# A change to a kernel

A Trainium2 kernel in raw Bass. Each change is traced through the code before it is run; then its result is given, and at the end why.

## The inputs

From the reference program:

~~~python
kernel_name = 'mk_hybrid_d1_jaxref_r4_d22c1f'
~~~

The reference program's inputs, by name, type and shape:

~~~text
L0_attn_a_x: float32 [4, 2048, 256]
L0_attn_a_W_q: float32 [256, 256]
L0_attn_a_W_k: float32 [256, 256]
L0_attn_a_W_v: float32 [256, 256]
L0_attn_a_W_o: float32 [256, 256]
L0_attn_a_b_o: float32 [256]
L0_attn_b_time_decay: float32 [256]
L0_attn_b_time_mix_k: float32 [256]
L0_attn_b_time_mix_v: float32 [256]
L0_attn_b_time_mix_r: float32 [256]
L0_attn_b_Wk: float32 [256, 256]
L0_attn_b_Wv: float32 [256, 256]
L0_attn_b_Wr: float32 [256, 256]
L0_attn_b_Wo: float32 [256, 256]
L0_ffn_W_exp: float32 [256, 1024]
L0_ffn_b_exp: float32 [1024]
L0_ffn_up_weights: float32 [10, 512, 2, 2]
L0_ffn_up_bias: float32 [1024]
L0_ffn_down_weights: float32 [10, 512, 2, 2]
L0_ffn_W_con: float32 [1024, 256]
L0_ffn_b_con: float32 [256]
L0_ffn_down_bias: float32 [256]
~~~

## The kernel

This version passes the check below. Parts that the changes do not touch are left out, as marked.

~~~python
from contextlib import ExitStack
import concourse.bass as bass
from concourse import mybir
F32 = mybir.dt.float32
BF16 = mybir.dt.bfloat16
F32R = mybir.dt.float32r
ALU = mybir.AluOpType
ACT = mybir.ActivationFunctionType
AX = mybir.AxisListType
P = 128
BATCH, SEQ, D = 4, 2048, 256
HEADS, HD = 16, 16
# ... lines 13 to 15 left out
HT = HID // P
# ... lines 17 to 37 left out
class Steps:
    LEAD = 46
    LATE = 4
    RING = 3
# ... lines 42 to 44 left out
    def __init__(self):
# ... lines 46 to 52 left out
        for g in range(GROUPS):
            self.first[g] = len(self.tiles)
            for kb in range(4 * g + 1):
# ... lines 56 to 61 left out
                self.add("pv", last + self.LATE, (g, kind, kb, last - 1, rounds, masked))
# ... lines 63 to 68 left out
            self.add("pv", last + self.LATE, (g, "wedge", 4 * g + 1, last - 1, rounds, masked))
# ... lines 70 to 74 left out
            self.add("pv", c + self.LATE, (g, "corner", 4 * g + 2, c, rounds, masked))
            rounds += 1
            self.add("o_copy", c + self.LATE, (g, rounds))
            self.add("ctx_store", c + 5, (g,))
            self.add("inv_store", c + 16, (g,))
        self.n = len(self.tiles)
        self.rounds = rounds
        self.masked = masked
        self.peaks = []
        for g in range(GROUPS):
            for p in range(2):
                for qb in range(TT):
                    for j in range(g):
                        self.peaks.append(("full", g, p, qb, j))
            for p in range(2):
                self.peaks.append(("whole", g, p, 3, g))
            for p in range(2):
                self.peaks.append(("mixed", g, p, 0, g))
            self.peaks.append(("halves", g, 0, 1, g))
            s = len(self.peaks) - 1 - self.LEAD
            self.add("shift_max", s + 1, (g, len(self.peaks)))
            self.add("shift_turn", s + 4, (g,))
            self.add("shift_send", s + 4, (g,))
            assert s + 16 <= self.first[g]
        assert len(self.peaks) == self.n and self.n % 4 == 0
        for i in range(self.PIECES):
            self.add("load", self.PIECE_AT * (i + 1) - self.n, (i,))
        self.add("values", 3 - self.n, ())
        self.banks = 2 * self.n
        self.lap = -(-2 * self.banks // self.RING) * self.RING
    def add(self, kind, step, what):
        self.plan.setdefault(kind, []).append((step, what))
    def due(self, kind, step, u, before=True, after=True):
        for rel in (-1, 0, 1):
            if (rel < 0 and not before) or (rel > 0 and not after):
                continue
            for s, what in self.plan[kind]:
                if s == step - rel * self.n:
                    yield (u + rel, rel) + what
    def peak_due(self, step, u, after=True):
        j = step + self.LEAD
        if j < self.n:
            yield u, 0, j
        elif after:
            yield u + 1, 1, j - self.n
    def place(self, z, s, par):
        return (self.banks * z + 2 * s + par) % self.RING
    def freed(self, u, z, s, par):
        i = self.banks * z + 2 * s + par
        at = i - self.RING + 1
        if i < self.RING:
            back = self.lap + i - self.RING
            while back >= 2 * self.banks:
                back -= self.RING
            at = back + 1 - 2 * self.banks
        return self.banks * (u - z) + at
ST = Steps()
def wait(eng, sem, value):
    if isinstance(value, int) and value <= 0:
        return
    eng.wait_ge(sem, value)
def apart(eng):
    eng.nop(nofuse=True)
class Shared:
    pass
LOW = 7
HIGH = STAGES - LOW
class Shelf:
    def __init__(self, nc, start, end):
        self.nc, self.at, self.end = nc, start, end
    def __call__(self, name, shape, dtype=F32):
        size = 2 if dtype == BF16 else 4
        for n in shape[1:]:
            size *= n
        here = self.at
        self.at += -(-size // 32) * 32
        assert self.at <= self.end, (name, self.at, self.end)
        return self.nc.alloc_sbuf_tensor_at(name, shape, dtype, offset=here)
def consts_phase(nc, k, w):
    with ExitStack() as ctx:
        shelf = Shelf(nc, k.map.late, k.map.project_early)
# ... lines 156 to 164 stand in the diff
        stage_w = sb("stage_weights", [P, 2, HT, 4 * (P - 1)])
        high_w = sb("high_weights", [P, 2, HIGH, HT // 2, 4])
        paths = sb("paths", [P, 2, HT, 2 * (P - 1)])
        bit = sb("bit", [P, 2, LOW])
        low_down = sb("low_down", [P, HID])
        exp_cols = sb("exp_cols", [P, HT, D + 1])
        up_x = [sb(f"up_x{i}", [P, HT, D + 1]) for i in range(2)]
        down_x = [sb(f"down_x{i}", [P, HT, D + 1]) for i in range(2)]
        scaled = sb("scaled", [P, HT, D + 1])
        up_bias = sb("up_bias_cols", [P, HT])
        square = sb("square_weights", [P, 3, CT, D])
        wo_t = sb("wo_turned", [P, CT, D])
        rows = sb("bias_rows", [1, 3, D])
        up_matrix = sb("up_matrix", [P, CT, HID])
        down_matrix = sb("down_matrix", [P, HT, D])
        bank = ps("c_bank", [P, 8, 512])
        con_loaded = sem("c_con_loaded")
        exp_loaded = sem("c_exp_loaded")
        square_loaded = sem("c_square_loaded")
        rows_loaded = sem("c_rows_loaded")
        small_loaded = sem("c_small_loaded")
        stage_loaded = [[sem(f"c_stage_loaded{i}_{m}") for m in range(LOW)] for i in range(2)]
        bits_made = sem("c_bits_made")
        ident_step = sem("c_ident_step")
# ... lines 189 to 194 stand in the diff
        high_scaled = sem("c_high_scaled")
        high_done = sem("c_high_done")
        turned = sem("c_turned")
        exp_copied = sem("c_exp_copied")
        square_copied = sem("c_square_copied")
        composed = sem("c_composed")
        vo_copied = sem("c_vo_copied")
        applied = sem("c_applied")
        up_copied = sem("c_up_copied")
        down_applied = sem("c_down_applied")
        down_copied = sem("c_down_copied")
        bias_ready = sem("c_bias_ready")
        up_turned = sem("c_up_turned")
        matrix_copied = sem("c_matrix_copied")
        matrix_stored = k.matrix_stored
        block = ctx.enter_context(nc.Block())
        PAIRS = HT // 2
        HIGH_OPS = HIGH * PAIRS * 2
        def pair(stage, n):
            s = 2 ** (stage - LOW)
            a = (n // s) * 2 * s + n % s
            return a, a + s
        def stage_loads(eng, which, weights):
            for m in range(LOW):
                pairs, span = 2 ** m, 2 ** (m + 1)
                src = weights[m].rearrange("(t b k) r c -> b t (k r c)", t=HT, k=pairs)
                at = slice(4 * (pairs - 1), 4 * (2 * pairs - 1))
                if span < P // span:
                    for i in range(span):
                        eng.dma_start(stage_w[i::span, which, :, at], src).then_inc(stage_loaded[which][m], 16)
                else:
                    for b in range(P // span):
                        eng.dma_start(stage_w[b * span:(b + 1) * span, which, :, at],
                                      src[b].unsqueeze(0).broadcast_to([span, HT, 4 * pairs]))\
# ... lines 229 to 234 stand in the diff
            sp.dma_start(down_x[0][:, 0:HT // 2, 0:D], con[0]).then_inc(con_loaded, 16)
            stage_loads(sp, 0, w.up_weights)
            for i, m in enumerate((w.b_o, w.b_con, w.down_bias)):
                sp.dma_start(rows[:, i], m.rearrange("(o n) -> o n", o=1)).then_inc(rows_loaded, 16)
            for i, m in enumerate((w.time_decay, w.time_mix_v, w.time_mix_r)):
                sp.dma_start(k.channel[:, i, :], m.rearrange("(t p) -> p t", p=P),
                             allow_slow_non_contiguous=True).then_inc(small_loaded, 16)
            sp.dma_start(up_bias[:], w.up_bias.rearrange("(t p) -> p t", p=P),
                         allow_slow_non_contiguous=True).then_inc(small_loaded, 16)
            for i, m in enumerate((w.W_q, w.W_k, w.W_v)):
                sp.dma_start(k.w_raw[:, :, i * D:(i + 1) * D], m.rearrange("(t p) n -> p t n", p=P))\
                    .then_inc(k.w_loaded, 16)
            for j in range(2):
                sp.dma_start(k.x_early[:, j], w.x[0, j * BLK:(j + 1) * BLK].rearrange("(j p) c -> p j c", p=P))\
                    .then_inc(k.a_x_loaded[j], 16)
            for t in range(4):
                sp.wait_ge(down_copied, t + 1)
                sp.dma_start(k.down_dram[:, 2 * t:2 * t + 2], down_matrix[:, 2 * t:2 * t + 2]).then_inc(matrix_stored, 16)
            for c in range(CT):
                sp.wait_ge(matrix_copied, c + 1)
                sp.dma_start(k.up_dram[:, c], up_matrix[:, c]).then_inc(matrix_stored, 16)
        @block.gpsimd
        def _(pool):
            pool.memset(k.ident[:], 0.0).then_inc(ident_step, 1)
            pool.wait_ge(ident_step, 1)
            pool.affine_select(out=k.ident[:], in_=k.ident[:], compare_op=ALU.not_equal, fill=1.0, base=0,
                               pattern=[[-1, P]], channel_multiplier=1).then_inc(ident_step, 1)
            pool.memset(k.minus_half[:], -0.5).then_inc(made, 1)
            pool.wait_ge(rows_loaded, 3 * 16)
            pool.tensor_tensor(rows[:, 1], rows[:, 1], rows[:, 2], ALU.add).then_inc(rows_added, 1)
            pool.wait_ge(rows_added, 1)
            pool.partition_broadcast(k.row_bias[:, 0, :], rows[:, 0]).then_inc(made, 1)
            pool.partition_broadcast(k.row_bias[:, 1, :], rows[:, 1]).then_inc(made, 1)
            pool.wait_ge(made, 3)
            for j in range(2):
                k.inverse_std_of_input(pool, 0, j)
        @block.vector
        def _(dve):
            count = [0]
            def high_stages(which, x, stages, base, between=lambda m: None):
                for m, stage in enumerate(stages):
                    src, dst = x[m % 2], x[(m + 1) % 2]
                    for n in range(PAIRS):
                        a, b = pair(stage, n)
                        for r, out in enumerate((a, b)):
                            rc = 2 * r + 1 if which == 0 else 2 + r
                            wide = D + 1 if which == 0 else D
                            dve.wait_ge(high_scaled, base + (m * PAIRS + n) * 2 + r + 1)
                            dve.scalar_tensor_tensor(
                                dst[:, out, 0:wide], src[:, b, 0:wide],
                                high_w[:, which, stage - LOW, n, rc:rc + 1], scaled[:, 2 * n + r, 0:wide],
                                ALU.mult, ALU.add).then_inc(high_done, 1)
                    between(m)
                    dve.wait_ge(high_done, base + (m + 1) * PAIRS * 2)
            def bits():
                for m in range(LOW):
                    v = k.ident[:].rearrange("p (b c s) -> p c b s", c=2, s=2 ** m)
                    for c in range(2):
                        dve.tensor_reduce(bit[:, c, m:m + 1], v[:, c], AX.XY, ALU.max).then_inc(bits_made, 1)
                dve.wait_ge(bits_made, 2 * LOW)
# ... lines 295 to 309 stand in the diff
                        before = paths[:, which, :, pairs - 2:2 * (pairs - 1)]
                        ins = dve.tensor_tensor(out.rearrange("p t (r j) -> p t j r", r=2),
                                                chosen[:, :, 0:2 * pairs].rearrange("p t (j r) -> p t j r", r=2),
                                                before.unsqueeze(3).broadcast_to([P, HT, pairs, 2]), ALU.mult)
                        ins.then_inc(low_step, 1)
                        count[0] += 1
                        dve.wait_ge(low_step, count[0])
                dve.nop(nofuse=True).then_inc(low_stage, 1)
            dve.wait_ge(ident_step, 2)
            bits()
            high_stages(1, down_x, range(STAGES - 1, LOW - 1, -1), 0)
            low_paths(0)
            low_paths(1)
            for j in range(2):
                k.statistics_of_input(dve, 0, j)
            for c in range(CT):
                dve.wait_ge(k.w_high, c + 1)
                dve.tensor_tensor(k.w_half[1][:, c], k.w_raw[:, c], k.w_half[0][:, c], ALU.subtract).then_inc(k.w_low, 1)
            dve.wait_ge(small_loaded, 4 * 16)
            high_stages(0, up_x, range(LOW, STAGES), HIGH_OPS, lambda m: m < 2 and k.norm_of_input(dve, 0, m))
            dve.tensor_tensor(k.hidden_bias[:], up_x[HIGH % 2][:, :, D], up_bias[:], ALU.add).then_inc(bias_ready, 1)
            dve.wait_ge(bias_ready, 1)
        @block.scalar
        def _(act):
            con = w.W_con.rearrange("(h t p) n -> h p t n", h=2, p=P)
            act.dma_start(down_x[0][:, HT // 2:HT, 0:D], con[1]).then_inc(con_loaded, 16)
            for i, m in enumerate((w.up_weights, w.down_weights)):
                for s in range(HIGH):
                    act.dma_start(high_w[:, i, s], m[LOW + s].rearrange("(n p) r c -> p n (r c)", p=P))\
                        .then_inc(con_loaded, 16)
            act.dma_start(exp_rows[:], w.W_exp.rearrange("(t p) n -> p t n", p=P)).then_inc(exp_loaded, 16)
            act.dma_start(exp_cols[:, :, D], w.b_exp.rearrange("(t p) -> p t", p=P),
# ... lines 342 to 347 stand in the diff
                    act.wait_ge(high_done, m * PAIRS * 2)
                for n in range(PAIRS):
                    a, _ = pair(stage, n)
                    for r in range(2):
# ... lines 352 to 362 stand in the diff
                    .then_inc(square_copied, 1)
            act.wait_ge(k.w_loaded, 3 * 16)
            for c in range(CT):
                act.activation(k.w_half[0][:, c], k.w_raw[:, c], ACT.Copy).then_inc(k.w_high, 1)
            act.wait_ge(composed, 1)
            act.activation(k.w_vo[:], bank[:, 6].rearrange("p (a n) -> p a n", a=CT), ACT.Copy).then_inc(vo_copied, 1)
            act.wait_ge(small_loaded, 4 * 16)
            act.activation(k.channel[:, 3, :], k.channel[:, 0, :], ACT.Exp).then_inc(k.setup_done, 1)
            act.wait_ge(k.setup_done, 1)
            act.activation(k.channel[:, 4, :], k.channel[:, 3, :], ACT.Exp, scale=-1.0).then_inc(k.setup_done, 1)
            for t in range(HT):
                act.wait_ge(applied, t + 1)
                act.activation(up_x[0][:, t], bank[:, t, 0:D + 1], ACT.Copy).then_inc(up_copied, 1)
            for m, stage in enumerate(range(LOW, STAGES)):
                act.wait_ge(up_copied, HT)
                if m:
                    act.wait_ge(high_done, HIGH_OPS + m * PAIRS * 2)
                else:
                    act.wait_ge(high_done, HIGH_OPS)
                for n in range(PAIRS):
                    a, _ = pair(stage, n)
                    for r in range(2):
                        act.activation(scaled[:, 2 * n + r], up_x[m % 2][:, a], ACT.Copy,
                                       scale=high_w[:, 0, stage - LOW, n, 2 * r:2 * r + 1]).then_inc(high_scaled, 1)
                if m == 0:
                    act.wait_ge(low_turned, 1)
                    act.activation(low_down[:], bank[:, 0:2].rearrange("p b n -> p (b n)"), ACT.Copy).then_inc(low_copied, 1)
            for t in range(4):
                act.wait_ge(down_applied, t + 1)
                act.activation(down_matrix[:, 2 * t:2 * t + 2], bank[:, t].rearrange("p (t n) -> p t n", n=D),
                               ACT.Copy).then_inc(down_copied, 1)
            for c in range(CT):
                act.wait_ge(up_turned, c + 1)
                act.activation(up_matrix[:, c], bank[:, 4 + 2 * c:6 + 2 * c].rearrange("p b n -> p (b n)"),
                               ACT.Copy).then_inc(matrix_copied, 1)
            act.wait_ge(matrix_copied, CT)
            act.wait_ge(down_copied, 4)
        @block.tensor
        def _(pe):
            pe.wait_ge(ident_step, 2)
            pe.wait_ge(exp_loaded, 2 * 16)
            for t in range(HT):
                for c in range(CT):
                    ins = pe.transpose(bank[:, t // 2, (t % 2) * D + c * P:(t % 2) * D + (c + 1) * P],
                                       exp_rows[:, c, t * P:(t + 1) * P], k.ident[:])
                if t % 4 == 3:
                    ins.then_inc(turned, 1)
            pe.wait_ge(square_loaded, 3 * 16)
            for i in range(2):
                for a in range(CT):
                    for b in range(CT):
                        ins = pe.transpose(bank[:, 4 + i, b * D + a * P:b * D + (a + 1) * P],
                                           square[:, i, a, b * P:(b + 1) * P], k.ident[:])
            ins.then_inc(turned, 1)
            pe.wait_ge(square_copied, 2)
            for h in range(CT):
                for m in range(CT):
                    ins = pe.matmul(bank[:, 6, h * D:(h + 1) * D], square[:, 2, m, h * P:(h + 1) * P],
                                    wo_t[:, m, :], start=(m == 0), stop=(m == CT - 1))
            ins.then_inc(composed, 1)
            pe.wait_ge(low_stage, 1)
            pe.wait_ge(exp_copied, 2)
            pe.wait_ge(vo_copied, 1)
            for t in range(HT):
                pe.matmul(bank[:, t, 0:D + 1], paths[:, 0, t, P - 2:], exp_cols[:, t], start=True, stop=True)\
                    .then_inc(applied, 1)
            pe.wait_ge(low_stage, 2)
            pe.wait_ge(up_copied, HT)
            for t in range(HT):
                ins = pe.transpose(bank[:, t // 4, t % 4 * P:(t % 4 + 1) * P], paths[:, 1, t, P - 2:], k.ident[:])
            ins.then_inc(low_turned, 1)
            pe.wait_ge(low_copied, 1)
            pe.wait_ge(high_done, HIGH_OPS)
            for t in range(HT):
                ins = pe.matmul(bank[:, t // 2, (t % 2) * D:(t % 2 + 1) * D], low_down[:, t * P:(t + 1) * P],
                                down_x[HIGH % 2][:, t, 0:D], start=True, stop=True)
                if t % 2:
                    ins.then_inc(down_applied, 1)
            pe.wait_ge(high_done, 2 * HIGH_OPS)
            for c in range(CT):
# ... lines 443 to 446 left out
def project_phase(nc, k, w):
    with ExitStack() as ctx:
        sb = Shelf(nc, k.map.late + 16 * 1024, k.map.project_early)
        sem = lambda n: ctx.enter_context(nc.semaphore(n))
# ... lines 451 to 517 left out
        def _(pool):
            def masks():
# ... lines 520 to 524 left out
                for par in range(2):
                    for r in range(2):
                        row = r * HALF - par * HALF
                        rows = slice(par * HALF, (par + 1) * HALF)
# ... lines 529 to 573 left out
        def _(act):
            def turn(b, j):
# ... lines 576 to 579 left out
                for c in range(CT):
                    act.activation(xt[0][:, z, c], p_turn[:, c], ACT.Copy).then_inc(xt_done, 1)
            def body(b, j):
# ... lines 583 to 586 left out
                for m in range(2 * CT):
# ... lines 588 to 590 left out
                    act.activation(part[:, z, 0, m], p_qk[:, m], ACT.Copy).then_inc(part1, 1)
                wait(act, v_done, t + 1)
                for g in range(HG):
                    act.activation(
                        k.v_all[:, b * HG + g, TT * j:TT * j + TT, :],
                        p_v[:, :, g * GH * HD:(g + 1) * GH * HD], ACT.Copy).then_inc(v_copied, 1)
# ... lines 597 to 644 left out
def attention_phase(nc, k, w):
    with ExitStack() as ctx:
        sb = Shelf(nc, k.map.attention, k.map.masks)
        ps = lambda n, s, d=F32: ctx.enter_context(nc.psum_tensor(n, s, d))
        sem = lambda n: ctx.enter_context(nc.semaphore(n))
# ... lines 650 to 658 left out
        assert sb.at <= k.map.first_block
# ... lines 660 to 699 left out
        def half(par, n):
            return slice(par * HALF, par * HALF + n)
# ... lines 702 to 705 left out
        def _(sp):
# ... lines 707 to 730 left out
            def step(u, z, s, before, after):
# ... lines 732 to 738 left out
                for v, rel, g in ST.due("shift_send", s, u, before, after):
# ... lines 740 to 742 left out
                    for par in range(2):
                        rows = slice(par * HALF + PROD, par * HALF + ROWS)
                        for p in range(2):
                            at = (2 * par + p) * 8
                            sp.dma_start(q_op[y][rows, p, g * BLK:(g + 1) * BLK]
                                         .rearrange("r (a q) -> r a q", a=TT).bitcast(F32),
                                         shift_turned[at:at + 8].rearrange("c b q -> c (b q)"))\
# ... lines 750 to 767 left out
        def _(pool):
# ... lines 769 to 791 left out
            def step(u, z, s, before, after):
# ... lines 793 to 800 left out
                for v, rel, g, _ in ST.due("shift_max", s, u, before, after):
# ... lines 802 to 805 left out
                    pool.tensor_scalar(big[:], neg_max[:], 4097.0, None, ALU.mult).then_inc(split_step, 1)
# ... lines 807 to 819 left out
        def _(dve):
            def peak(v, j):
# ... lines 822 to 825 left out
                if kind in ("full", "whole"):
                    at = first + (0 if kind == "whole" else key if qb == 0 else 3 + key)
                    dve.tensor_reduce(part_max[:, g, 2 * p:2 * p + 2, at], tile, AX.X, ALU.max)\
# ... lines 829 to 837 left out
            def first_block(s):
# ... lines 839 to 858 left out
                elif s == 44:
                    wait(dve, k.w_ready, 1)
                    wait(dve, k.biased, 1)
                    for a in range(2):
                        ins = dve.tensor_tensor(k.x_mid_first[:, 2 * a:2 * a + 2], p_w[:, 2 * a:2 * a + 2],
                                                k.x_all[:, 0, 2 * a:2 * a + 2], ALU.add)
# ... lines 865 to 871 left out
                elif s == 48:
                    wait(dve, k.rstd_done[1], 1)
                    wait(dve, k.stats_done[1], TT)
                    for a in range(TT):
                        ins = dve.tensor_scalar(k.first_xn[:, a], k.x_mid_first[:, a], k.mean_var[:, 1, a, 0:1],
                                                k.rstd[:, 1, a:a + 1], ALU.subtract, ALU.mult)
# ... lines 878 to 912 left out
        def _(act):
            def step(u, z, s, before, after):
                if 0 <= s < N:
                    i = s + N * z
                    for par in range(2):
# ... lines 918 to 923 left out
                        act.activation(prob[:, i % ST.PBUF, par, :], p_s[:, ST.place(z, s, par)], ACT.Exp, scale=SCALE)\
                            .then_inc(prob_ready, 1)
                for v, rel, g, rounds in ST.due("o_copy", s, u, before, after):
# ... lines 927 to 929 left out
                    act.activation(o_t[:, g % 2], p_o[:], ACT.Copy).then_inc(o_copied, 1)
            units(act, step)
        @block.tensor
        def _(pe):
            def score_bank(u, z, s, par):
# ... lines 935 to 942 left out
                def product(at, p, kb, q0, n):
                    return pe.matmul(out[:, at:at + n], k_op[z][half(par, ROWS), p, kb * P:(kb + 1) * P],
# ... lines 945 to 968 left out
            def peak_bank(v, y, j, par):
                kind, g, p, qb, key = ST.peaks[j]
                bank = p_m[:, j % 2 * 2 + par]
                def product(at, p, qb, key, n, start):
                    q0 = g * BLK + qb * P
                    return pe.matmul(bank[:, at:at + n], q_op[y][half(par, PROD), p, q0:q0 + P],
# ... lines 975 to 987 left out
            def values_product(v, y, g, kind, kb, first, rounds, masked):
# ... lines 989 to 993 left out
                def product(h, kb, q0, slot, at, n, start, stop):
                    return pe.matmul(p_o[32 * h:32 * h + 2 * HD, q0:q0 + n], v_op[y][:, kb, h, :],
                                     prob[:, slot, h % 2, at:at + n], start=start, stop=stop,
# ... lines 997 to 1062 left out
def block_passes(nc, k, w):
    RAW = 4
    with ExitStack() as ctx:
        sb = lambda n, s, d=F32: shelf(f"d_{n}", s, d)
        ps = lambda n, s, d=F32: ctx.enter_context(nc.psum_tensor(f"d_{n}", s, d))
        sem = lambda n: ctx.enter_context(nc.semaphore(f"d_{n}"))
        num, inv = k.num, k.inv_rows
        shelf = Shelf(nc, k.map.attention_early, k.map.attention)
        hidden = [sb(f"hidden{i}", [P, HT, BLK], F32R) for i in range(2)]
        shelf = Shelf(nc, k.map.attention + 8 * 1024, k.map.first_block)
# ... lines 1073 to 1196 left out
        def _(pool):
            inverse_std = lambda i, t: k.inverse_std(pool, i, t)
            def body(first, b, j):
# ... lines 1200 to 1211 left out
                for a in range(TT):
                    ins = pool.tensor_tensor(x_bias[:, z, a], x_mid[z][:, a], k.row_bias[:, 1], ALU.add)
# ... lines 1214 to 1216 left out
        def _(dve):
# ... lines 1218 to 1225 left out
            def norm(i, x, out, t, out_free, out_value):
# ... lines 1227 to 1229 left out
                for a in range(TT):
                    ins = dve.tensor_scalar(out[:, a], x[:, a], mean_var[:, i, a, 0:1], rstd[:, i, a:a + 1],
                                            ALU.subtract, ALU.mult)
                ins.then_inc(xn_done[i], 1)
            def decay_sum(b, j, step):
                t = b * BPS + j
                if step == 0:
# ... lines 1237 to 1242 left out
                    for c in range(CT):
                        dve.tensor_tensor_scan(state[:, c, 1:BLK + 1],
                                               k.channel[:, 4, c:c + 1].broadcast_to([P, BLK]), mix_t[:, c],
                                               state[:, c, 0:1], ALU.mult, ALU.add).then_inc(summed, 1)
# ... lines 1247 to 1251 left out
                else:
# ... lines 1253 to 1255 left out
                    for c in range(CT):
                        ins = dve.scalar_tensor_tensor(out[:, c], diff[:, c], k.channel[:, m, c:c + 1],
                                                       state[:, c, 0:BLK], ALU.mult, ALU.add)
# ... lines 1259 to 1287 left out
            def front(first, b, j):
# ... lines 1289 to 1292 left out
                if first:
                    wait(dve, biased, t + 1)
                    for a in range(2):
                        ins = dve.tensor_tensor(x_mid[z][:, 2 * a:2 * a + 2], p_w[:, 2 * a:2 * a + 2],
                                                resident(t)[:, 2 * a:2 * a + 2], ALU.add)
                    ins.then_inc(w_read, 1)
                    wait(dve, w_read, t + 1)
                else:
                    wait(dve, gate_done, b * BPS + j + 1)
                    for a in range(2):
                        ins = dve.tensor_tensor(gate[:, 2 * a:2 * a + 2], p_mix[:, 2 * a:2 * a + 2],
                                                gate[:, 2 * a:2 * a + 2], ALU.mult)
                    ins.then_inc(w_read, 1)
                    wait(dve, w_read, t + 1)
                    dve.tensor_tensor(x_mid[z][:], gate, resident(b * BPS + j), ALU.add).then_inc(mid_ready, 1)
# ... lines 1308 to 1317 left out
            def back(first, b, j):
# ... lines 1319 to 1324 left out
                for a in range(2):
                    if last and a:
                        wait(dve, y_ready, t + 2)
                    ins = dve.tensor_tensor(out[:, 2 * a:2 * a + 2], p_y[:, 2 * a:2 * a + 2],
                                            x_bias[:, z, 2 * a:2 * a + 2], ALU.add)
# ... lines 1330 to 1357 left out
        def _(act):
            def copy_a(first, b, j):
                t = along(first, b, j)
                if first:
                    wait(act, scaled, t + 1)
                    wait(act, w_ready, t)
                    act.activation(a_t[:], num[:, j % 2], ACT.Copy).then_inc(copied_a, 1)
                else:
                    wait(act, turn_a, b * BPS + j + 1)
                    wait(act, diffed, CT * (b * BPS + j))
                    for c in range(CT):
                        ins = act.activation(mix_t[:, c], p_wide[:, c], ACT.Copy)
                    ins.then_inc(copied_a, 1)
            def copy_b(first, b, j):
# ... lines 1372 to 1374 left out
                for c in range(CT):
                    act.activation(x_t[0][:, c], p_turn[:, c], ACT.Copy).then_inc(copied_b, 1)
# ... lines 1377 to 1389 left out
            def high_half_of_values(b, j):
                wait(act, mixed, 2 * (b * BPS + j) + 2)
                act.activation(v_high[:], v_in, ACT.Copy).then_inc(v_split, 1)
            def high_half_of_vo():
                wait(act, w_ready, NBLK)
                act.activation(vo_high[:], k.w_vo[:], ACT.Copy).then_inc(vo_split, 1)
            def gelus(first, b, j, lo, hi):
                t = along(first, b, j)
                after = following(first, b, j)
                for m in range(lo, hi + (hi == HT)):
# ... lines 1400 to 1406 left out
                    if m > 0:
                        wait(act, gelu_done, HT * t + m)
                        act.activation(hidden[0][:, m - 1], gelu[:, (m - 1) % RAW], ACT.Copy).then_inc(h_high, 1)
# ... lines 1410 to 1528 left out
def shared_tensors(nc, k, w):
# ... lines 1530 to 1535 left out
    k.q_op = [shelf(f"q_op{z}", [P, 2, SEQ], F32R) for z, shelf in enumerate((even, odd))]
    k.k_op = [shelf(f"k_op{z}", [P, 2, SEQ], F32R) for z, shelf in enumerate((even, odd))]
# ... lines 1538 to 1552 left out
    k.w_half = [Shelf(nc, at, at + 6 * 1024)(f"w_half{i}", [P, CT, 3 * D], F32R)
                for i, at in enumerate((k.map.late + 8 * 1024, k.map.late))]
# ... lines 1555 to 1577 left out
    for i in range(4):
# ... lines 1579 to 1582 left out
        else:
            four = slice(h * HT // 2, (h + 1) * HT // 2)
# ... lines 1585 to 1597 left out
    def inverse_std_of_input(pool, b, j):
# ... lines 1599 to 1602 left out
        pool.tensor_scalar(var_eps[:, z], mean_var[:, z, :, 1], EPS, None, ALU.add).then_inc(k.in_eps_added, 1)
        wait(pool, k.in_eps_added, t + 1)
        pool.tensor_tensor(rstd[:, z], var_eps[:, z], k.minus_half[:], ALU.pow).then_inc(k.in_rstd_done, 1)
    def norm_of_input(dve, b, j):
# ... lines 1607 to 1611 left out
        for a in range(TT):
            dve.tensor_scalar(k.xn_in[:, z, a], k.x_early[:, z, a], mean_var[:, z, a, 0:1], rstd[:, z, a:a + 1],
                              ALU.subtract, ALU.mult).then_inc(k.xn_in_done, 1)
    k.statistics_of_input, k.inverse_std_of_input = statistics_of_input, inverse_std_of_input
    k.norm_of_input = norm_of_input
    def load_sums(sp, t):
        b, j = t // BPS, t % BPS
        for g in range(HG):
            rows = slice((g % 2) * HALF, (g % 2 + 1) * HALF)
# ... lines 1621 to 1623 left out
    def load_inverse(sp, t):
        b, j = t // BPS, t % BPS
        for g in range(HG):
            rows = slice((g % 2) * HALF, (g % 2 + 1) * HALF)
# ... lines 1628 to 1630 left out
    def normalise(pool, t):
# ... lines 1632 to 1634 left out
        pool.tensor_tensor(k.num[:, t % 2], k.num[:, t % 2], k.inv_rows[:], ALU.mult).then_inc(k.scaled, 1)
    def add_bias(pool, t):
# ... lines 1637 to 1642 left out
        for a in range(TT):
            ins = pool.tensor_tensor(k.x_all[:, t, a], k.x_all[:, t, a], k.row_bias[:, 0], ALU.add)
        ins.then_inc(k.biased, 1)
    def inverse_std(pool, i, t):
        wait(pool, k.stats_done[i], TT * (t + 1))
        apart(pool)
        pool.tensor_scalar(k.var_eps[:, i], k.mean_var[:, i, :, 1], EPS, None, ALU.add).then_inc(k.eps_added[i], 1)
# ... lines 1650 to 1673 left out
    k.w_high = sem("a_w_high")
# ... lines 1675 to 1697 left out
def hybrid_block(nc, w):
# ... lines 1699 to 1705 left out
    with ExitStack() as ctx:
        sb = lambda n, s, d=F32: ctx.enter_context(nc.sbuf_tensor(n, s, d))
        sem = lambda n: ctx.enter_context(nc.semaphore(n))
# ... lines 1709 to 1746 left out
~~~

## The check

Each version is built for the chip and then run in the instruction-level simulator with its race detector on. The run must end, and the outputs must be finite and agree with the reference within bounds. A version can fail by a data race, a semaphore race, a deadlock, NaN or inf, wrong values, a read of memory that it has not written, or a refusal by the build. The simulator fills memory that was never written with NaN and refuses most reads of bytes that still belong to an earlier tile. The race detector takes semaphore waits and drains, with what follows from them, as order. Queue order serves between TensorE's matmuls and transposes, except in the row-tile case below; on another engine it does not order a compute instruction's write after an earlier compute instruction's read, whatever the distance. It also counts as data races, when nothing orders them, two engines on one PSUM bank and 32-partition quadrant, reads included; two matmuls from different row tiles of one tiling mode into one bank and quadrant; and two Pool instructions in which different Q7 cores both read or both write the same 16 partitions, the cores being counted from each operand's start partition. A wait on an engine's compute instruction covers its earlier compute instructions. Most reads of SBUF or PSUM bytes last written under another tensor's name are refused, padding included.

## Change 1, to the kernel above

~~~diff
--- before.py
+++ after.py
@@ -156,9 +156,9 @@
         early = Shelf(nc, k.map.values, k.map.operands)
         matrices = Shelf(nc, k.map.operands, k.map.late)
         sb = lambda n, s, d=F32: (early if n in ("stage_weights", "high_weights", "up_x0", "up_x1", "scaled") else
-                                  matrices if n.endswith("_matrix") else shelf)(n, s, d)
+                                  matrices if n.endswith("_matrix") or n == "other" else shelf)(n, s, d)
         chosen = sb("chosen", [P, HT, P])
-        other = sb("other", [P, HT, P])
+        other = sb("other", [P, 2, HT, 2 * (P - 1)])
         exp_rows = sb("exp_rows", [P, CT, HID])
         ps = lambda n, s, d=F32: ctx.enter_context(nc.psum_tensor(n, s, d))
         sem = lambda n: ctx.enter_context(nc.semaphore(n))
@@ -189,6 +189,7 @@
         made = sem("c_made")
         rows_added = sem("c_rows_added")
         low_step = sem("c_low_step")
+        other_made = sem("c_other_made")
         low_stage = sem("c_low_stage")
         low_turned = sem("c_low_turned")
         low_copied = sem("c_low_copied")
@@ -229,6 +230,10 @@
                             .then_inc(stage_loaded[which][m], 16)
         def stage_loads_of(m):
             return 16 * min(2 ** (m + 1), P // 2 ** (m + 1))
+        def weights_of(which, m):
+            pairs = 2 ** m
+            both = stage_w[:, which, :, 4 * (pairs - 1):4 * (2 * pairs - 1)].rearrange("p t (x c) -> p c t x", c=2)
+            return both, slice(2 * (pairs - 1), 2 * (2 * pairs - 1))
         @block.sync
         def _(sp):
             con = w.W_con.rearrange("(h t p) n -> h p t n", h=2, p=P)
@@ -295,15 +300,12 @@
             def low_paths(which):
                 for m in range(LOW):
                     pairs = 2 ** m
-                    both = stage_w[:, which, :, 4 * (pairs - 1):4 * (2 * pairs - 1)].rearrange("p t (x c) -> p c t x", c=2)
+                    both, at = weights_of(which, m)
                     dve.wait_ge(stage_loaded[which][m], stage_loads_of(m))
-                    dve.tensor_scalar(other[:, :, 0:2 * pairs], both[:, 1], bit[:, 1, m:m + 1], None, ALU.mult)\
-                        .then_inc(low_step, 1)
-                    count[0] += 1
-                    dve.wait_ge(low_step, count[0])
-                    out = paths[:, which, :, 2 * (pairs - 1):2 * (2 * pairs - 1)]
+                    dve.wait_ge(other_made, LOW * which + m + 1)
+                    out = paths[:, which, :, at]
                     dve.scalar_tensor_tensor(out if m == 0 else chosen[:, :, 0:2 * pairs], both[:, 0], bit[:, 0, m:m + 1],
-                                             other[:, :, 0:2 * pairs], ALU.mult, ALU.add).then_inc(low_step, 1)
+                                             other[:, which, :, at], ALU.mult, ALU.add).then_inc(low_step, 1)
                     count[0] += 1
                     dve.wait_ge(low_step, count[0])
                     if m:
@@ -342,6 +344,12 @@
                           allow_slow_non_contiguous=True).then_inc(exp_loaded, 16)
             for i, m in enumerate((w.Wr, w.Wo, w.Wv)):
                 act.dma_start(square[:, i], m.rearrange("(t p) n -> p t n", p=P)).then_inc(square_loaded, 16)
+            def second_column(which):
+                for m in range(LOW):
+                    both, at = weights_of(which, m)
+                    act.wait_ge(stage_loaded[which][m], stage_loads_of(m))
+                    act.activation(other[:, which, :, at], both[:, 1], ACT.Copy, scale=bit[:, 1, m:m + 1])\
+                        .then_inc(other_made, 1)
             act.wait_ge(con_loaded, 8 * 16)
             for m, stage in enumerate(range(STAGES - 1, LOW - 1, -1)):
                 if m:
@@ -352,11 +360,14 @@
                         act.activation(scaled[:, 2 * n + r, 0:D], down_x[m % 2][:, a, 0:D], ACT.Copy,
                                        scale=high_w[:, 1, stage - LOW, n, r:r + 1]).then_inc(high_scaled, 1)
             stage_loads(act, 1, w.down_weights)
+            act.wait_ge(bits_made, 2 * LOW)
+            second_column(0)
             for t in range(2):
                 act.wait_ge(turned, t + 1)
                 act.activation(exp_cols[:, 4 * t:4 * t + 4, 0:D],
                                bank[:, 2 * t:2 * t + 2, :].rearrange("p b (t n) -> p (b t) n", n=D),
                                ACT.Copy).then_inc(exp_copied, 1)
+            second_column(1)
             for i, dst in enumerate((k.w_r, wo_t)):
                 act.wait_ge(turned, 3)
                 act.activation(dst[:], bank[:, 4 + i].rearrange("p (a n) -> p a n", a=CT), ACT.Copy)\
~~~

### Trace

1. The diff, hunk by hunk.
 - Allocation: `other` moves from the `late` shelf to `matrices` (`k.map.operands` to `k.map.late`) and grows from `[P, HT, P]` to `[P, 2, HT, 2 * (P - 1)]`.
 - Semaphores: `other_made` is added.
 - Helper: `weights_of(which, m)` returns the stage-weight view and the column slice.
 - DVE `low_paths`: the `tensor_scalar` into `other`, its `low_step` increment and its wait go; a wait on `other_made` comes in, and `other[:, which, :, at]` is read.
 - ACT: `second_column(which)` is defined.
 - ACT: a wait on `bits_made` and `second_column(0)` are added before the two exp copies, and `second_column(1)` after them.

2. Constants. `bank` has 8 banks and is indexed by `t in range(HT)`; `down_matrix` is stored as four pairs, so HT = 8 and HID = 1024. `con_loaded` is waited for at 8 * 16: two halves of W_con plus 2 * HIGH loads, so HIGH = 3. D = 256 and CT = 2 (`exp_loaded` at 2 * 16 agrees).

3. Do the slices agree? At m = 0, pairs = 1, `at` = 0:2, and `both` covers stage columns 0:4, split into x = 2 and c = 2. At m = 3, `at` = 14:30, width 16. At m = 6, pairs = 64, `at` = 126:254, width 128. Each `both[:, 1]` is [P, 8, 2*pairs], matching `other[:, which, :, at]`. `paths` uses the same slice as the old `out`. Shapes close.

4. Is the new ACT instruction legal and fed? `act.activation(other[:, which, :, at], both[:, 1], ACT.Copy, scale=bit[:, 1, m:m + 1])` computes func(scale * in + bias) with a per-partition scale, as the Trainium skill's ScalarE page allows. All operands are fp32 SBUF. `bit` is written by DVE with 2 * 7 increments, and ACT has `act.wait_ge(bits_made, 2 * LOW)`. The weights are covered by `act.wait_ge(stage_loaded[which][m], stage_loads_of(m))`. For m = 0 that is 16 * min(2, 64) = 32, for m = 6 it is 16 * min(128, 1) = 16, matching the DMA loops. Closed.

5. Could ACT and DVE block each other? DVE runs `bits()` first, without ACT. It then runs `high_stages(1, ...)`, which needs `high_scaled`. ACT issues all 24 of those scales before `second_column(0)`; its own waits there are on earlier stages of `high_done`. Up-weight DMAs come from SP before any SP wait; down-weight DMAs come from `stage_loads(act, 1, w.down_weights)`, issued before ACT's new waits. PE's `turned` increments need only `ident_step`, `exp_loaded`, `square_loaded`. No cycle.

6. Counts. `other_made` reaches 7 after which = 0 and 14 after which = 1, in ACT order; DVE waits for `LOW * which + m + 1`, that is 1..7 and then 8..14. One engine increments it, so each value names one instruction. `low_step` now gains 1 at m = 0 and 2 at each later m, and `count` follows each. The removed wait ordered only the old write of `other`; the slices no longer repeat, so there is no reuse of `other` to guard.

7. What does moving `other` do to the `late` shelf? `Shelf.__call__` hands out addresses in call order. Before, from `k.map.late`: `chosen` took 8 * 128 * 4 = 4096 bytes (0 to 4096), `other` took 4096 to 8192, `exp_rows` took 2 * 1024 * 4 = 8192 bytes (8192 to 16384). `stage_weights` and `high_weights` go to `early`, so `paths` began at 16384.

 After: `chosen` is 0 to 4096, `exp_rows` 4096 to 12288, and `paths` begins at 12288. `paths` takes 2 * 8 * 254 * 4 = 16256 bytes, ending at 28544.

8. Does anything else have fixed addresses in that range? `k.w_half = [Shelf(nc, at, at + 6 * 1024)(f"w_half{i}", [P, CT, 3 * D], F32R) for i, at in enumerate((k.map.late + 8 * 1024, k.map.late))]`. Each is 2 * 768 * 4 = 6144 bytes. So `w_half[0]` is at late + 8192 to 14336, and `w_half[1]` at late + 0 to 6144.

 Before, `w_half[0]` lay within `exp_rows`, and `w_half[1]` within `chosen` and `other`. Now `w_half[0]` covers the last 4096 bytes of `exp_rows` and the first 2048 bytes of `paths` (12288 to 14336). In elements that is 512 floats per partition: `paths[:, 0, 0, 0:254]`, `paths[:, 0, 1, 0:254]` and `paths[:, 0, 2, 0:4]`. All are live data of which = 0. The c = 1 half of `w_half[0]`, at 11264 to 14336, is the one that reaches in.

9. The `exp_rows` part: PE transposes read it, and ACT waits for `turned` at 2 and then 3 before `act.activation(k.w_half[0][:, c], ...)`. DVE writes `w_half[1]`, now over 2048 bytes of `exp_rows`, only after `k.w_high`, which follows those ACT waits. That part is ordered.

10. The `paths` part: is ACT's write ordered with DVE's use of `paths[:, 0]`? DVE writes `out = paths[:, which, :, at]` at every m and reads `before` from it for m > 0. ACT writes `w_half[0]` after `bits_made`, `stage_loaded`, `turned` and `w_loaded`.
 - `bits_made` is incremented before any `low_paths` instruction.
 - `turned` comes from PE before PE waits for `low_stage`.
 - `stage_loaded` and `w_loaded` come from DMA.
 - `high_done`, at the stages waited for by then, also precedes `low_paths` on DVE.

 Thus ACT waits for no increment that follows DVE's writes of `paths[:, 0]`. In the other direction, the last value DVE waits for before the end of `low_paths(0)` is `other_made` 7, which ACT gives ahead of the `w_half[0]` write; DVE's `k.w_high` wait stands after both `low_paths` calls. So ACT's write is unordered with DVE's writes and reads of those bytes. ACT being busy with fourteen scalings first does not create order.

11. What would follow in time? If DVE writes first, ACT overwrites the products, and the PE matmul `paths[:, 0, t, P - 2:]` at t = 0 and 1 reads bytes last written under `w_half0`. If ACT writes first, `dve.tensor_tensor(k.w_half[1][:, c], k.w_raw[:, c], k.w_half[0][:, c], ALU.subtract)` at c = 1 reads bytes that belong to `paths`. Both are refused reads, but each needs the second of the two writes to have happened, and that write is already the unordered one.

12. Remaining places. `other` in the `matrices` shelf precedes `up_matrix` and `down_matrix` (8192 bytes each), a sum of 32640 bytes. The bounds of that region and any other early tenant stand in lines left out, so no verdict rests on them. The tensors behind `paths` shift down by 4096 bytes with `paths`; `w_half` ends at 14336, below them.

13. Weighing. The ACT part moved off DVE is sound in shapes, counts and waits. The side effect is the fault: removing 4096 bytes from the `late` shelf slides `paths` under the fixed `w_half[0]`. The conflict between ACT and DVE on 2048 bytes of SBUF exists on every schedule and is met at the second write, before the bad read by PE or DVE. The forecast is a data race, with a read of another tensor's bytes as its later consequence.

Verdict before the run: it fails with a data race (chance of passing: 3 in 100).

### Result

The version failed with a data race.

~~~text
RaceCondition: Single-core race (core 0)
WRITE(w_half0_70) without proper synchronization with prior op READ(paths_96) which is DVE instruction #41, but this WRITE is only synchronized with DVE instructions through #30.
Prior Instruction I-269 : DVE TensorTensor wait:S[c_low_step]>=2 out=[dt.float32@paths_96_set+2:[[4064, 128], [254, 8], [1, 2], [2, 2]]] in=[dt.float32@chosen_91_set:[[1024, 128], [128, 8], [1, 4]], dt.float32@paths_96_set:[[4064, 128], [254, 8], [1, 2], [0, 2]]] op=AluOpType.mult  update:S[c_low_step]++1
Current Instruction I-544 : ACT Activation out=[dt.float32r@w_half0_70_set+768:[[1536, 128], [1, 768]]] in=[dt.float32@w_raw_64_set+768:[[1536, 128], [1, 768]], 0, 1, 0] func=ActivationFunctionType.Copy  update:S[a_w_high]++1
~~~

## Trying a fix

Step 10 found it: `w_half0_70_set+768` is the c = 1 write, and the prior `TensorTensor`, at `c_low_step` 2, is the m = 1 product reading and writing `paths[:, 0]`. The repair must return the 4096 bytes that `other` held in `shelf`.

~~~diff
--- before.py
+++ after.py
@@ -159,4 +159,5 @@
                                   matrices if n.endswith("_matrix") or n == "other" else shelf)(n, s, d)
         chosen = sb("chosen", [P, HT, P])
+        shelf.at += 4 * HT * P
         other = sb("other", [P, 2, HT, 2 * (P - 1)])
         exp_rows = sb("exp_rows", [P, CT, HID])
~~~

`exp_rows` returns to late + 8192 and `paths` to late + 16384, beyond the end of `w_half[0]` at 14336, and the shelf total equals the passing version's. The gap holds part of `w_half[1]`. The remaining risk is `matrices`: `up_matrix` and `down_matrix` sit 16256 bytes higher, and a later writer there may not wait for `matrix_stored`. Those lines are left out, so some doubt stays. Chance of passing: 80 in 100.

The patched version passed the check.

The run confirms that the address gap ends the race; the patched version was not run on a chip. The patch cures the fault, adds no order and keeps the whole change, giving up the 4096 bytes freed on `shelf`. "The repair must return the 4096 bytes" overstates: 2048 would put `paths` at 14336, where `w_half[0]` ends. The forecast's doubt about `matrices` rests, as it says, on left-out lines.

## Why change 1 failed

When two engines touch the same SBUF bytes and at least one of them writes, something must order the two accesses; here, ACT's and DVE's accesses to disjoint bytes need no such order. Tensors placed by offset get no order from their names. Before the change addresses alone protected these lines: `paths` began 2048 bytes above the end of `w_half[0]`. A chip would be harmed whenever timing lets ACT overwrite live products (not run); the Trainium skill's architecture page calls unsynchronised access to the same memory a real hazard.

The trace in hindsight. The address sums in steps 7 and 8, with the missing order in step 10, decided it. One slip stands in step 10: "the last value DVE waits for before the end of `low_paths(0)` is `other_made` 7". The last wait there is `low_step` at 1 + 6 * 2 = 13, DVE's own increment; `other_made` 7 is the last value from ACT, so the conclusion holds. Step 2's remark that `exp_loaded` at 2 * 16 agrees with CT = 2 is no support either: that semaphore counts the DMAs of `w.W_exp` and `w.b_exp`, whatever CT is; CT = D / P = 2 stands without it. Step 12 left the room in `matrices` open because its bounds are left out; the patched version keeps `other` there and passes, which settles that doubt for the check.

To carry over. When a change removes or moves a tensor on a shelf that allocates in call order, recompute the addresses of every later tensor on it against tensors placed at fixed offsets in the same region, and check what orders any pair that newly overlaps.
